# A change to a kernel

A Trainium2 kernel in raw Bass. Each change is traced through the code before it is run; then its result is given, and at the end why.

## The inputs

From the reference program:

~~~python
kernel_name = 'mk_flamingo_gated_d1_seqx_r4_4456f3'
~~~

The reference program's inputs, by name, type and shape:

~~~text
x: float32 [32, 112, 512]
ctx_512: float32 [32, 375, 128]
g_xattn: float32 [1]
g_ffn: float32 [1]
L0_xattn_Wq: float32 [2048, 512]
L0_xattn_w_kc_q: float32 [16, 128, 384]
L0_xattn_w_kc_kv: float32 [16, 128, 128]
L0_xattn_W_qr: float32 [16, 384, 64]
L0_xattn_W_kr: float32 [16, 128, 64]
L0_xattn_Wo: float32 [512, 2048]
L0_ffn_w1: float32 [2048, 512]
L0_ffn_w2: float32 [512, 2048]
~~~

## The kernel

This version passes the check below. Parts that the changes do not touch are left out, as marked.

~~~python
from contextlib import ExitStack
import numpy as np
import concourse.bass as bass
from concourse import mybir
F32 = mybir.dt.float32
BF16 = mybir.dt.bfloat16
F32R = mybir.dt.float32r
ALU = mybir.AluOpType
ACT = mybir.ActivationFunctionType
AX = mybir.AxisListType
P = 128
B, S, DM = 32, 112, 512
L, LJ = 375, 3
LP = L // LJ
H, K, DC, DQ, R = 16, 128, 128, 384, 64
HID = 2048
GB = 4
NG = B // GB
GT = GB * S
CH = 4
CW = CH * S
CPB = H // CH
NC = GB * CPB
# ... lines 24 to 33 left out
def shape_constants():
# ... lines 35 to 41 left out
    return {"cos_q": cq, "sin_q": sq, "cos_k": cos.reshape(LP, LJ, DC).astype(np.float32),
            "sin_k": sin.reshape(LP, LJ, DC).astype(np.float32), "identity": np.eye(P, dtype=np.float32)}
def program(nc, t):
    with ExitStack() as ctx:
# ... lines 46 to 48 left out
        gate_x = sb("gate_x", [P, 1])
        gate_f = sb("gate_f", [P, 1])
        bank = ctx.enter_context(nc.psum_tensor("bank", [P, 8, BANK], F32))
        with ExitStack() as inner:
# ... lines 53 to 59 left out
            with ExitStack() as s:
                prepare(nc, t, w, s, ident, gate_x, gate_f, bank)
# ... lines 62 to 66 left out
        halves = sb("halves", [S, B, 6])
        with ExitStack() as s:
            w = {"Wvo": s.enter_context(nc.sbuf_tensor("Wvo", [P, H, 2, DM], F32R))}
            attend(nc, t, w, s, ident, gate_x, halves, bank)
        with ExitStack() as inner:
# ... lines 72 to 81 left out
            with ExitStack() as s:
                ffn(nc, t, w, s, ident, stat, rstd, root, halves, bank)
def rstd_steps(nc, dve, act_root, done, stat, halves, rstd, root):
    v, y, r = root[:, 0, :], root[:, 1, :], root[:, 2, :]
    for b in range(B):
        last = nc.vector.bn_aggr(stat[:, b, :], halves[:, b, :])
    last.then_inc(done, 1)
    dve.wait_ge(done, 1)
    nc.vector.tensor_scalar(v, stat[:, :, 1], EPS, None, ALU.add).then_inc(done, 1)
# ... lines 91 to 93 left out
    nc.vector.tensor_tensor(r, v, r, ALU.mult).then_inc(done, 1)
    dve.wait_ge(done, 4)
    nc.vector.tensor_tensor(r, r, y, ALU.add).then_inc(done, 1)
    dve.wait_ge(done, 5)
    nc.vector.tensor_scalar(r, r, 0.5, None, ALU.mult).then_inc(done, 1)
# ... lines 99 to 101 left out
def prepare(nc, t, w, s, ident, gate_x, gate_f, bank):
    def sb(name, shape, dt=F32):
        return s.enter_context(nc.sbuf_tensor(name, shape, dt))
    def sem(name):
        return s.enter_context(nc.semaphore(name))
# ... lines 107 to 109 left out
    qr_in = sb("qr_in", [P, 2, 3, R])
    kr_in = sb("kr_in", [P, 2, R])
    kv_in = sb("kv_in", [P, 2, DC])
    woT = sb("woT", [P, DM])
    rT = sb("rT", [R, 2, DM])
# ... lines 115 to 117 left out
    halves = sb("x_halves", [S, GB, 6])
    stat = sb("x_stat_sb", [S, GB, 2])
    small = sb("x_small", [S, 4, GB])
    fixed_in, head_in = sem("fixed_in"), [sem("head_in0"), sem("head_in1")]
    x_got = [sem(f"x_got{i}") for i in range(GB)]
    stored, xT_kept = sem("wvo_stored"), sem("xT_kept")
    x_stat, x_step, x_rooted, normed, x_turned, x_high, x_read = (
        sem("x_stat"), sem("x_step"), sem("x_rooted"), sem("x_normed"), sem("x_turned"), sem("x_high"), sem("x_read"))
    turned, small_out, folded, head_done = sem("turned"), sem("small_out"), sem("folded"), sem("head_done")
    wq_high, wvo_high, kc_high, kc_done = sem("wq_high"), sem("wvo_high"), sem("kc_high"), sem("kc_done")
    wq_out, a_out, made = sem("wq_out"), sem("a_out"), sem("made")
# ... lines 129 to 131 left out
    def _(sp):
        sp.dma_start(ident[:, :], t["identity"][:, :]).then_inc(fixed_in, 16)
        sp.dma_start(gate_x[:, :], t["g_xattn"].rearrange("(a b) -> a b", a=1).to_broadcast((P, 1))).then_inc(fixed_in, 16)
        sp.dma_start(gate_f[:, :], t["g_ffn"].rearrange("(a b) -> a b", a=1).to_broadcast((P, 1))).then_inc(fixed_in, 16)
        def one(ap, h):
            return ap[bass.ds(h, 1), :, :].rearrange("a q r -> (a q) r")
        def load(hh, p):
# ... lines 139 to 141 left out
            row = bass.ds(h * K, K)
            sp.dma_start(wq_in[:, p, :], t["L0_xattn_Wq"][row, :]).then_inc(head_in[p], 16)
            sp.dma_start(wo_in[:, p, :, :], t["L0_xattn_Wo"].rearrange("(m p) k -> p m k", p=P)[:, :, row]).then_inc(head_in[p], 16)
            for j, p0, a, b in QPERM:
                sp.dma_start(qr_in[p0:p0 + b - a, p, j, :], t["L0_xattn_W_qr"][bass.ds(h, 1), a:b, :].rearrange("a q r -> (a q) r")).then_inc(head_in[p], 16)
                sp.dma_start(kc_in[:, p, j, p0:p0 + b - a], t["L0_xattn_w_kc_q"][bass.ds(h, 1), :, a:b].rearrange("a k q -> (a k) q")).then_inc(head_in[p], 16)
            sp.dma_start(kr_in[:, p, :], one(t["L0_xattn_W_kr"], h)).then_inc(head_in[p], 16)
            sp.dma_start(kv_in[:, p, :], one(t["L0_xattn_w_kc_kv"], h)).then_inc(head_in[p], 16)
        def store(h):
            sp.wait_ge(made, h + 2)
            sp.dma_start(t["wvo"][bass.ds(h, 1), :, :, :].rearrange("a p k d -> (a p) k d"), wvo[:, :, :].bitcast(F32)).then_inc(stored, 16)
        def store_rows(g):
            sp.wait_ge(x_read, g * GB + (GB + 2))
            sp.dma_start(t["xT"][bass.ds(g, 1), :, :].rearrange("a p c -> (a p) c"),
# ... lines 156 to 158 left out
        with sp.Fori(0, H // 2 - 1) as hh:
# ... lines 160 to 165 left out
        store_rows(NG - 1)
        sp.wait_ge(xT_kept, 16 * (NG + 1))
        sp.wait_ge(stored, 16 * (H + 1))
    @block.gpsimd
    def _(pool):
        def load_x(g, b):
            pool.wait_ge(x_turned, g * GB + (b + 1))
            pool.dma_start(rows[:, b, :], t["x"][bass.ds(g * GB + b, 1), :, :].rearrange("a s d -> (a s) d")).then_inc(x_got[b], 16)
        pool.sem_inc(kc_done, 2)
        for b in range(GB):
            load_x(0, b)
        def body(hh, more):
            for p in range(2):
                h = hh * 2 + p
                high, low = (w["Wkq"][:, part, bass.ds(h, 1), :, :].rearrange("p a j q -> p (a j) q") for part in range(2))
                pool.wait_ge(head_in[p], (hh + 1) * (16 * HEAD_DMAS))
                nc.gpsimd.tensor_copy(high, kc_in[:, p, :, :]).then_inc(kc_high, 1)
                pool.wait_ge(kc_high, h + 1)
                nc.gpsimd.tensor_tensor(low, kc_in[:, p, :, :], high.bitcast(F32), ALU.subtract).then_inc(kc_done, 1)
            if more:
                for b in range(GB):
                    load_x(hh + 1, b)
        with pool.Fori(0, NG - 1) as hh:
            body(hh, True)
        body(NG - 1, False)
    @block.tensor
    def _(pe):
        pe.wait_ge(fixed_in, 48)
        pe.sem_inc(head_done, 2)
        pe.sem_inc(x_turned, GB)
        with pe.Fori(0, H // 2) as hh:
            for p in range(2):
# ... lines 198 to 202 left out
                mm.then_inc(turned, 1)
                for i in range(KT):
                    nc.tensor.transpose(bank[:, 1, i * P:(i + 1) * P], wo_in[:, p, i, :], ident[:, :])
                for j in range(3):
                    nc.tensor.transpose(bank[0:R, 2, j * P:(j + 1) * P], qr_in[:, p, j, :], ident[:, :])
                nc.tensor.transpose(bank[0:R, 2, DQ:DQ + P], kr_in[:, p, :], ident[:, :]).then_inc(turned, 1)
                pe.wait_ge(small_out, h * 2 + 2)
                pe.wait_ge(a_out, h + 1)
                for j in range(3):
                    mm = nc.tensor.matmul(bank[:, 3, j * P:(j + 1) * P], rT[:, p, j * P:(j + 1) * P], rT[:, p, DQ:DQ + P], start=True, stop=True)
# ... lines 213 to 215 left out
            for b in range(GB):
                n = hh * GB + b
                pe.wait_ge(normed, n + 1)
                pe.wait_ge(x_read, n + 1)
                for i in range(KT):
                    mm = nc.tensor.transpose(bank[:, 5 + b % 2, i * S:(i + 1) * S], rows[:, b, i * P:(i + 1) * P], ident[0:S, 0:S])
                mm.then_inc(x_turned, 1)
    def wqT(part, h):
        return w["WqT"][:, part, bass.ds(h, 1), :, :].rearrange("p a t k -> p (a t k)")
    @block.scalar
    def _(act):
        act.wait_ge(fixed_in, 48)
        nc.scalar.activation(gate_x[:, :], gate_x[:, :], ACT.Tanh)
        nc.scalar.activation(gate_f[:, :], gate_f[:, :], ACT.Tanh)
        act.sem_inc(stored, 16)
        act.sem_inc(xT_kept, 16)
        with act.Fori(0, H // 2) as hh:
            for p in range(2):
# ... lines 234 to 239 stand in the diff
                act.wait_ge(stored, h * 16 + 16)
                nc.scalar.copy(wvo[:, 0, :], bank[:, 4, :]).then_inc(wvo_high, 1)
                if p == 0:
                    act.wait_ge(x_step, hh * 8 + 3)
                    nc.scalar.activation(small[:, 1, :], small[:, 0, :], ACT.Sqrt).then_inc(x_rooted, 1)
            act.wait_ge(xT_kept, hh * 16 + 16)
            for b in range(GB):
                act.wait_ge(x_turned, hh * GB + (b + 1 + GB))
                nc.scalar.copy(xT[:, 0, :, b, :], bank[:, 5 + b % 2, 0:GT].rearrange("p (t s) -> p t s", t=KT)).then_inc(x_high, 1)
    @block.vector
    def _(dve):
        dve.sem_inc(wq_out, 1)
        dve.sem_inc(a_out, 1)
        dve.sem_inc(made, 1)
        dve.sem_inc(x_read, 2)
        with dve.Fori(0, H // 2) as hh:
            for p in range(2):
                h = hh * 2 + p
# ... lines 258 to 264 stand in the diff
                nc.vector.tensor_tensor(wvo[:, 1, :], bank[:, 4, :], wvo[:, 0, :].bitcast(F32), ALU.subtract).then_inc(made, 1)
                if p == 0:
                    v, y, r = small[:, 0, :], small[:, 1, :], small[:, 2, :]
                    for b in range(GB):
                        dve.wait_ge(x_got[b], (hh + 1) * 16)
                        last = nc.vector.bn_stats(halves[:, b, :], rows[:, b, :])
                    last.then_inc(x_stat, 1)
                    dve.wait_ge(x_stat, hh + 1)
                    nc.vector.memset(v, EPS).then_inc(x_step, 1)
                    for b in range(GB):
                        last = nc.vector.bn_aggr(stat[:, b, :], halves[:, b, :])
                    last.then_inc(x_step, 1)
                    dve.wait_ge(x_step, hh * 8 + 2)
                    nc.vector.tensor_tensor(v, stat[:, :, 1], v, ALU.add).then_inc(x_step, 1)
            dve.wait_ge(x_rooted, hh + 1)
            nc.vector.reciprocal(r, y).then_inc(x_step, 1)
            dve.wait_ge(x_step, hh * 8 + 4)
            nc.vector.tensor_tensor(r, v, r, ALU.mult).then_inc(x_step, 1)
            dve.wait_ge(x_step, hh * 8 + 5)
            nc.vector.tensor_tensor(r, r, y, ALU.add).then_inc(x_step, 1)
            dve.wait_ge(x_step, hh * 8 + 6)
            nc.vector.tensor_scalar(r, r, 0.5, None, ALU.mult).then_inc(x_step, 1)
# ... lines 287 to 289 left out
            for b in range(GB):
                nc.vector.tensor_scalar(rows[:, b, :], rows[:, b, :], stat[:, b, 0:1], small[:, 3, b:b + 1],
                                        ALU.subtract, ALU.mult).then_inc(normed, 1)
# ... lines 293 to 296 left out
def project(nc, t, w, s, bank):
    def sb(name, shape, dt=F32):
        return s.enter_context(nc.sbuf_tensor(name, shape, dt))
    def sem(name):
        return s.enter_context(nc.semaphore(name))
# ... lines 302 to 307 left out
    table_in, xnT_got = sem("table_in"), sem("xnT_got")
    kept = [sem("absorbed_kept0"), sem("absorbed_kept1")]
    q_made, q_high_ready, qT_ready, big_made, swap_ready, part_done = (
        sem("q_made"), sem("q_high_ready"), sem("qT_ready"), sem("big_made"), sem("swap_ready"), sem("part_done"))
    summed, eff_made, eff_ready = sem("rope_summed"), sem("eff_made"), sem("eff_ready")
# ... lines 313 to 315 left out
    def _(sp):
        sp.dma_start(cos_q[:, :, :], t["cos_q"][:, :, :]).then_inc(table_in, 16)
        sp.dma_start(sin_q[:, :, :], t["sin_q"][:, :, :]).then_inc(table_in, 16)
        with sp.Fori(0, NG) as g:
            for h in range(H):
                sp.wait_ge(eff_ready, g * H + (h + 2))
                sp.dma_start(t["absorbed"][bass.ds(g * H + h, 1), :, :].rearrange("a p c -> (a p) c"),
                             absorbed[:, h % 2, :]).then_inc(kept[h % 2], 16)
        for q in range(2):
            sp.wait_ge(kept[q], 16 * (NG * H // 2 + 1))
    @block.gpsimd
    def _(pool):
        def load_rows(g):
            pool.dma_start(xnT[:, :, :, :, :].rearrange("p k t b s -> p (k t b s)"),
                           t["xT"][bass.ds(g, 1), :, :].rearrange("a p c -> (a p) c")).then_inc(xnT_got, 16)
        def body(g, more):
            for h in range(H):
                if more and h == H - 2:
                    pool.wait_ge(q_made, g * H + H)
                    load_rows(g + 1)
                r = rope[:, h % 2, :, :, :]
                for m, j in enumerate(ORDER):
                    pool.wait_ge(part_done, (g * H + h) * 3 + (m + 1))
                    nc.gpsimd.tensor_tensor(r[:, 0, j, :], r[:, 0, j, :], r[:, 1, j, :], ALU.add).then_inc(summed, 1)
        load_rows(0)
        with pool.Fori(0, NG - 1) as g:
            body(g, True)
        body(NG - 1, False)
    @block.tensor
    def _(pe):
# ... lines 346 to 373 left out
        with pe.Fori(0, NG) as g:
# ... lines 375 to 382 left out
    def _(act):
        act.sem_inc(eff_ready, 1)
        act.sem_inc(kept[0], 16)
        act.sem_inc(kept[1], 16)
        with act.Fori(0, NG) as g:
            for h in range(H + 3):
                if h < H:
# ... lines 390 to 392 left out
                    nc.scalar.copy(q_high[:, h % 2, :], bank[:, 6, 0:GT]).then_inc(q_high_ready, 1)
                if h >= 3:
# ... lines 395 to 397 left out
                    nc.scalar.copy(absorbed[:, k % 2, :], bank[:, 7, 0:GT]).then_inc(eff_ready, 1)
                if 1 <= h <= H:
                    k = h - 1
                    act.wait_ge(big_made, g * H + h)
                    nc.scalar.copy(rope[0:64, k % 2, 1, 1, :], bank[64:128, 3 * (k % 2) + 1, 0:GT])
                    nc.scalar.copy(rope[64:128, k % 2, 1, 1, :], bank[0:64, 3 * (k % 2) + 1, 0:GT]).then_inc(swap_ready, 1)
    @block.vector
    def _(dve):
        dve.sem_inc(qT_ready, 1)
# ... lines 407 to 409 left out
        def rotate(g, h):
# ... lines 411 to 414 left out
            def part(kind, j, src, tab):
                return nc.vector.tensor_tensor(r[:, kind, j:j + 1, :].rearrange("p j (b s) -> p j b s", b=GB),
                                               src, table(tab, j, j + 1, 1), ALU.mult)
# ... lines 418 to 424 left out
        with dve.Fori(0, NG) as g:
# ... lines 426 to 433 left out
def attend(nc, t, w, s, ident, gate_x, halves, bank):
    def sb(name, shape, dt=F32):
        return s.enter_context(nc.sbuf_tensor(name, shape, dt))
    def sem(name):
        return s.enter_context(nc.semaphore(name))
    cos_k, sin_k = sb("cos_k_sb", [LP, LJ, DC]), sb("sin_k_sb", [LP, LJ, DC])
# ... lines 440 to 444 left out
    kv_raw = sb("kv_raw", [LP, LJ, DC])
    kv_tmp = sb("kv_tmp", [LP, LJ, DC])
    kv_sb = sb("kv_sb", [LP, 2, LJ, DC + 1])
    kvT_parts = sb("kvT_parts", [P, 2, 2, LJ, LP], F32R)
    top3 = sb("top3", [LP, 2, CH, S])
    neg_max = sb("neg_max", [S, 2, CH])
    shift = sb("shift", [S, 2, CH, S], BF16)
    probs = sb("probs", [LP, 2, LJ, CW])
    ctx_n = sb("ctx_n", [S, 2, CH // 2, DC])
    r_sum = sb("r_sum", [S, 2, CH // 2])
    x_res = sb("x_res", [S, GB, DM])
    x1 = sb("x1_rows", [S, GB, DM])
    fixed_in, wvo_got, ones_set = sem("fixed_in2"), sem("wvo_got"), sem("ones_set")
    q_got = [sem(f"q_got{c}") for c in range(CPB)]
    q_high, q_ready = sem("q_part_high"), sem("q_part_ready")
    kv_got, kv_step, kv_ready = sem("kv_got"), sem("kv_step"), sem("kv_ready")
    kv_turned, kvT_high, kvT_ready = sem("kv_turned"), sem("kvT_high"), sem("kvT_ready")
    scored, top3_ready, top3_turned, max_ready, shift_ready, shifted = (
        sem("scored"), sem("top3_ready"), sem("top3_turned"), sem("max_ready"), sem("shift_ready"), sem("shifted"))
    probs_ready, ctx_made, sum_read, ctx_ready, ctx_turned, ctxT_ready = (
# ... lines 465 to 470 stand in the diff
    def score_tiles(i):
        return bank[0:LP, 3 * (i % 2):3 * (i % 2) + LJ, 0:CW]
    top3_T = bank[0:S, 7, 0:CH * P].rearrange("p (u l) -> p u l", u=CH)[:, :, 0:LP]
# ... lines 474 to 480 stand in the diff
        b, h = i // CPB, CH * (i % CPB)
        return QC[:, h:h + CH, b, :]
    def halves_of(i, e):
        b, h = i // CPB, CH * (i % CPB) + e * (CH // 2)
        return QC[:, h:h + CH // 2, b, :]
    def flat(ap):
        return ap.rearrange("p u s -> p (u s)")
    def groups(eng, body):
        with eng.Fori(0, NG - 1) as g:
            body(g, True)
        body(NG - 1, False)
    @block.sync
    def _(sp):
        def load_q(g, c):
            sp.dma_start(QC[:, c * CH:(c + 1) * CH, :, :].rearrange("p h b s -> p h (b s)"),
                         t["absorbed"][bass.ds(g * H + c * CH, CH), :, :].rearrange("h p c -> p h c")).then_inc(q_got[c], 16)
        def body(g, more):
            for b in range(GB):
                sp.wait_ge(x1_ready, g * GB + (b + 1))
                sp.dma_start(x_res[:, b, :], t["x"][bass.ds(g * GB + b, 1), :, :].rearrange(
                    "a s d -> (a s) d")).then_inc(res_got[b], 16)
            if more:
                for c in range(CPB):
                    sp.wait_ge(part_low, g * H + (c + 1) * CH)
                    load_q(g + 1, c)
            for b in range(GB):
                sp.wait_ge(x1_ready, g * GB + (b + 5))
                sp.dma_start(t["x1"][bass.ds(g * GB + b, 1), :, :].rearrange("a s d -> (a s) d"),
                             x1[:, b, :]).then_inc(x1_kept[b], 16)
        for tab, name in ((cos_k, "cos_k"), (sin_k, "sin_k")):
            sp.dma_start(tab[:, :, :], t[name][:, :, :]).then_inc(fixed_in, 16)
        for c in range(CPB):
            load_q(0, c)
        groups(sp, body)
        for q in range(GB):
            sp.wait_ge(x1_kept[q], 16 * (NG + 1))
    @block.gpsimd
    def _(pool):
        def load_kv(n):
            pool.dma_start(kv_raw[:, :, :], t["ctx_512"][bass.ds(n, 1), :, :].rearrange(
                "a (p j) d -> (a p) j d", j=LJ)).then_inc(kv_got, 16)
        def sines(n):
            pool.wait_ge(kv_got, n * 16 + 16)
            half = DC // 2
            nc.gpsimd.tensor_tensor(kv_tmp[:, :, 0:half], kv_raw[:, :, half:DC], sin_k[:, :, 0:half], ALU.mult)
            nc.gpsimd.tensor_tensor(kv_tmp[:, :, half:DC], kv_raw[:, :, 0:half], sin_k[:, :, half:DC], ALU.mult).then_inc(kv_step, 1)
        def cosines(n, q, load, wait=True):
            pool.wait_ge(kv_step, n * 2 + 1)
            nc.gpsimd.tensor_tensor(kv_raw[:, :, :], kv_raw[:, :, :], cos_k[:, :, :], ALU.mult).then_inc(kv_step, 1)
            pool.wait_ge(kv_step, n * 2 + 2)
            if wait:
                pool.wait_ge(ctx_made, n * CREDIT)
            nc.gpsimd.tensor_tensor(kv_sb[:, q, :, 0:DC], kv_raw[:, :, :], kv_tmp[:, :, :], ALU.add).then_inc(kv_ready, 1)
            if load:
                pool.wait_ge(kv_ready, n + 1)
                load_kv(n + 1)
        def q_rest(g, i):
            pool.wait_ge(q_high, g * NC + (i + 1))
            nc.gpsimd.tensor_tensor(q_parts[:, i % 2, 1, :, :], chunk(i), q_parts[:, i % 2, 0, :, :].bitcast(F32),
                                    ALU.subtract).then_inc(q_ready, 1)
        def body(g, more):
            for i in range(NC + 1):
                if i + 1 < NC:
                    q_rest(g, i + 1)
                if next_batch(i, more, 0):
                    sines(g * GB + (i // CPB + 1))
                if next_batch(i, more, 1):
# ... lines 548 to 553 stand in the diff
        pool.wait_ge(fixed_in, 32)
        nc.gpsimd.memset(kv_sb[:, :, :, DC:DC + 1], 1.0).then_inc(ones_set, 1)
        sines(0)
        cosines(0, 0, True, wait=False)
        q_rest(0, 0)
        groups(pool, body)
    @block.tensor
    def _(pe):
        pe.sem_inc(ctx_made, CREDIT)
        def turn_kv(g, b):
            pe.wait_ge(kv_ready, g * GB + (b + 1))
# ... lines 565 to 571 stand in the diff
                pe.wait_ge(kvT_ready, g * GB + (b + 1))
# ... lines 573 to 578 stand in the diff
                nc.tensor.matmul(out, k_high, c_high, start=True, stop=False, skip_group_check=True)
                nc.tensor.matmul(out, k_high, c_low, start=False, stop=False, skip_group_check=True)
                mm = nc.tensor.matmul(out, k_low, c_high, start=False, stop=False, skip_group_check=True)
# ... lines 582 to 588 stand in the diff
            for u in range(CH):
                mm = nc.tensor.transpose(top3_T[:, u, :], top3[:, i % 2, u, :], ident[0:LP, 0:LP])
            mm.then_inc(top3_turned, 1)
        def add_shift(g, i):
            pe.wait_ge(shift_ready, g * NC + (i + 1))
            for j in range(LJ):
                mm = nc.tensor.matmul(score_tiles(i)[:, j, :], ones_b[0:S, 0:LP], flat(shift[:, i % 2, :, :]),
                                      start=False, stop=True, skip_group_check=True)
            mm.then_inc(shifted, 1)
        def context(g, i, e):
            pe.wait_ge(probs_ready, g * NC + (i + 1))
            if 2 * i + e:
                pe.wait_ge(ctx_ready, g * (2 * NC) + (2 * i + e))
            for u in range(CH // 2):
                a = (e * (CH // 2) + u) * S
                for j in range(LJ):
                    mm = nc.tensor.matmul(ctx_out[:, u, :], probs[:, i % 2, j, a:a + S], kv_sb[:, (i // CPB) % 2, j, :],
                                          start=(j == 0), stop=(j == LJ - 1), skip_group_check=True)
            mm.then_inc(ctx_made, 1)
        def turn_context(g, i, e):
            n = 2 * i + e
            pe.wait_ge(ctx_ready, g * (2 * NC) + (n + 1))
            if n:
                pe.wait_ge(ctxT_ready, g * (2 * NC) + n)
            for u in range(CH // 2):
                mm = nc.tensor.transpose(bank[:, 7, u * S:(u + 1) * S], ctx_n[:, e, u, :], ident[0:S, 0:S])
            mm.then_inc(ctx_turned, 1)
# ... lines 616 to 627 stand in the diff
                if i < NC:
                    turn_max(g, i, more)
                if 2 <= i < NC + 2:
# ... lines 631 to 639 stand in the diff
                for m in range(KT):
                    high, low = (w["Wvo"][:, h, part, m * P:(m + 1) * P] for part in range(2))
                    c_high, c_low = (ctx_parts[:, h % 2, part, :] for part in range(2))
                    nc.tensor.matmul(bank[:, m, 0:GT], high, c_high, start=(h == 0), stop=False)
                    nc.tensor.matmul(bank[:, m, 0:GT], high, c_low, start=False, stop=False)
                    mm = nc.tensor.matmul(bank[:, m, 0:GT], low, c_high, start=False, stop=(h == H - 1))
                mm.then_inc(part_used, 1)
            mm = None
            pe.wait_ge(outT_ready, g * 2 + 2)
            for b in range(GB):
                for m in range(KT):
                    mm = nc.tensor.transpose(bank[0:S, 4 + b, m * P:(m + 1) * P], outT[:, m, b * S:(b + 1) * S], ident[:, :])
                mm.then_inc(out_turned, 1)
        pe.wait_ge(ones_set, 1)
        turn_kv(0, 0)
        groups(pe, body)
    @block.scalar
    def _(act):
        def kvT_lead(g, b):
            act.wait_ge(kv_turned, g * GB + (b + 1))
            nc.scalar.copy(kvT_parts[:, b % 2, 0, :, :], kvT_out).then_inc(kvT_high, 1)
        def q_lead(g, i):
            if i < CPB:
                act.wait_ge(q_got[i], g * 16 + 16)
            if i >= 2:
                act.wait_ge(scored, g * NC + (i - 1))
            nc.scalar.copy(q_parts[:, i % 2, 0, :, :], chunk(i)).then_inc(q_high, 1)
        def norm_context(g, i, e):
            n = 2 * i + e
            act.wait_ge(sum_read, g * (2 * NC) + (n + 1))
            if n >= 2:
                act.wait_ge(ctx_turned, g * (2 * NC) + (n - 1))
            for u in range(CH // 2):
                last = nc.scalar.activation(ctx_n[:, e, u, :], ctx_out[:, u, 0:DC], ACT.Copy, scale=r_sum[:, e, u:u + 1])
            last.then_inc(ctx_ready, 1)
        def copy_context(g, i, e):
            act.wait_ge(ctx_turned, g * (2 * NC) + (2 * i + e + 1))
            nc.scalar.copy(halves_of(i, e), bank[:, 7, 0:(CH // 2) * S].rearrange("p (h s) -> p h s", h=CH // 2)).then_inc(ctxT_ready, 1)
        def high(g, h):
            act.wait_ge(ctxT_ready, g * (2 * NC) + (2 * (NC - CPB) + h // (CH // 2) + 1))
            if h >= 2:
                act.wait_ge(part_used, g * H + (h - 1))
            nc.scalar.copy(ctx_parts[:, h % 2, 0, :], QC[:, h, :, :].rearrange("p b s -> p (b s)")).then_inc(part_high, 1)
        def body(g, more):
# ... lines 684 to 689 stand in the diff
                    norm_context(g, i - 2, 0)
                if 1 <= i <= NC:
                    k = i - 1
                    act.wait_ge(shifted, g * NC + (k + 1))
                    act.wait_ge(ctx_made, (g * NC + k) * 2 + (CREDIT - 2))
                    nc.scalar.activation(probs[:, k % 2, :, :], score_tiles(k), ACT.Exp).then_inc(probs_ready, 1)
# ... lines 696 to 720 stand in the diff
                                    ctx_parts[:, h % 2, 0, :].bitcast(F32), ALU.subtract).then_inc(part_low, 1)
        def kvT_rest(g, b):
            dve.wait_ge(kvT_high, g * GB + (b + 1))
            nc.vector.tensor_tensor(kvT_parts[:, b % 2, 1, :, :], kvT_out, kvT_parts[:, b % 2, 0, :, :].bitcast(F32),
                                    ALU.subtract).then_inc(kvT_ready, 1)
# ... lines 726 to 733 stand in the diff
                                            AX.X, ALU.max).then_inc(top3_ready, 1)
                if i >= 2:
                    invert(g, i - 2, 0)
                if i < NC:
                    dve.wait_ge(top3_turned, g * NC + (i + 1))
                    nc.vector.tensor_reduce(neg_max[:, i % 2, :], top3_T, AX.X, ALU.max, negate=True).then_inc(max_ready, 1)
                    dve.wait_ge(max_ready, g * NC + (i + 1))
                    if i >= 2:
                        dve.wait_ge(shifted, g * NC + (i - 1))
                    nc.vector.tensor_tensor(
                        shift[:, i % 2, :, :], ident[0:S, 0:S].rearrange("p (a s) -> p a s", a=1).to_broadcast((S, CH, S)),
                        neg_max[:, i % 2, :].rearrange("p (u a) -> p u a", a=1).to_broadcast((S, CH, S)),
# ... lines 746 to 770 stand in the diff
    def sem(name):
        return s.enter_context(nc.semaphore(name))
    IN = 4
    ident_b = sb("ident_b", [P, P], BF16)
    ones_f = sb("ones_f", [P, P])
    w_in = sb("w_in", [P, IN, HID])
    magnitude = sb("magnitude", [P, HID])
    low = sb("low", [P, 2, HID], BF16)
    tern = sb("tern", [P, 2, HID], BF16)
    total = sb("total", [P, IN, 1])
    scale = sb("scale", [P, IN, 3])
    diag = sb("diag", [P, 2, P])
    w_got = [sem(f"wg{i}") for i in range(IN)]
    summed, scale_step, low_ready, tern_ready, w_turned, w_out, row_made, row_out, ident_set = (
        sem("summed"), sem("scale_step"), sem("low_ready"), sem("tern_ready"), sem("w_turned"), sem("w_out"),
        sem("row_made"), sem("row_out"), sem("ident_set"))
    NT = KT + HT
    block = s.enter_context(nc.Block())
# ... lines 789 to 799 left out
    def _(pool):
        for n in range(NT):
# ... lines 802 to 805 left out
            nc.gpsimd.tensor_scalar(low[:, q, 0:width], w_in[:, n % IN, 0:width], scale[:, n % IN, 2:3], None,
                                    ALU.is_lt).then_inc(low_ready, 1)
    @block.vector
    def _(dve):
        nc.vector.memset(ones_f[:, :], 1.0)
        nc.vector.tensor_copy(ident_b[:, :], ident[:, :]).then_inc(ident_set, 1)
        for n in range(NT + 2):
            if n < NT:
                sc = scale[:, n % IN, :]
                dve.wait_ge(summed, n + 1)
                nc.vector.tensor_scalar(sc[:, 0:1], total[:, n % IN, :], 1.0 / tile_of(n)[0], 1e-5, ALU.mult, ALU.max).then_inc(scale_step, 1)
                dve.wait_ge(scale_step, 3 * n + 1)
                nc.vector.tensor_scalar(sc[:, 1:2], sc[:, 0:1], 0.5, None, ALU.mult).then_inc(scale_step, 1)
                nc.vector.tensor_scalar(sc[:, 2:3], sc[:, 0:1], -0.5, None, ALU.mult).then_inc(scale_step, 1)
            if 1 <= n <= NT:
# ... lines 821 to 824 left out
                nc.vector.tensor_scalar(diag[:, q, :], ident[:, :], scale[:, k % IN, 0:1], None, ALU.mult)
                dve.wait_ge(low_ready, k + 1)
                nc.vector.scalar_tensor_tensor(tern[:, q, 0:width], w_in[:, k % IN, 0:width], scale[:, k % IN, 1:2],
                                               low[:, q, 0:width], ALU.is_gt, ALU.subtract).then_inc(tern_ready, 1)
            if n >= 2:
# ... lines 830 to 832 left out
                if k < KT:
                    nc.vector.tensor_scalar(w["w2s"][:, k * P:(k + 1) * P], bank[:, 6 + q, 0:P], gate_f[:, :], None, ALU.mult).then_inc(row_out, 1)
# ... lines 835 to 851 left out
    def _(act):
        seen = 0
        for step in range(NT + 2):
# ... lines 855 to 867 left out
            if n < KT:
                for half in range(2):
                    last = nc.scalar.copy(w["w2T"][:, half * 8:half * 8 + 8, n * P:(n + 1) * P],
                                          bank[:, 3 * q + half, :].bitcast(BF16).rearrange("p (i c) -> p i c", c=P))
            else:
                m = n - KT
                last = nc.scalar.copy(w["w1T"][:, :, m * P:(m + 1) * P],
                                      bank[:, 3 * q, 0:BANK // 2].bitcast(BF16).rearrange("p (i c) -> p i c", c=P))
            last.then_inc(w_out, 1)
def ffn(nc, t, w, s, ident, stat, rstd, root, halves, bank):
    def sb(name, shape, dt=F32):
        return s.enter_context(nc.sbuf_tensor(name, shape, dt))
    def sem(name):
        return s.enter_context(nc.semaphore(name))
    RING = 4
    NQ = 4
    x1 = sb("x1_in", [S, RING, DM])
# ... lines 885 to 894 left out
    low = sb("minus_magic", [P, 1])
    x_got = [sem(f"f_xg{i}") for i in range(RING)]
    kept = [sem(f"f_k{i}") for i in range(RING)]
    root_done, root_step, shift_ready = sem("f_root_done"), sem("f_root_step"), sem("f_shift")
    y_ready, y_step, y_quant, y_turned, yT_ready = (
        sem("y_ready"), sem("y_step"), sem("y_quant"), sem("y_turned"), sem("yT_ready"))
    hid_made, hid_ready, gelu_done, h_maxed, h_step, h_quant, h_turned, hT_even, hT_odd = (
        sem("hid_made"), sem("hid_ready"), sem("gelu_done"), sem("h_maxed"), sem("h_step"), sem("h_quant"),
        sem("h_turned"), sem("hT_even"), sem("hT_odd"))
    z_made, z_ready, out_ready = sem("z_made"), sem("z_ready"), sem("out_ready")
    block = s.enter_context(nc.Block())
    def pipeline(eng, step):
        for o in range(-2, 1):
            step(0, o)
        with eng.Fori(0, 7) as i:
# ... lines 910 to 919 left out
    def rows(ap, n):
        return ap[bass.ds(n, 1), :, :].rearrange("a s d -> (a s) d")
# ... lines 922 to 924 left out
    def _(sp):
        def step(i, o):
            n = tile(i, o + 3)
            if n is not None:
                sp.wait_ge(out_ready, n + 1)
                sp.dma_start(x1[:, (o + 3) % RING, :], rows(t["x1"], n)).then_inc(x_got[(o + 3) % RING], 16)
# ... lines 931 to 935 left out
        sp.dma_start(x1[:, 0, :], rows(t["x1"], 0)).then_inc(x_got[0], 16)
# ... lines 937 to 940 left out
    def _(pool):
        pool.sem_inc(out_ready, 4)
        for q in range(RING):
            pool.sem_inc(kept[q], 16)
        def step(i, o):
            n, r = tile(i, o - 1), (o - 1) % RING
            if n is not None:
                pool.wait_ge(z_ready, n + 2)
                pool.wait_ge(kept[r], turn(i, o - 1) * 16)
                nc.gpsimd.tensor_tensor(out[:, r, :], z[:, (o - 1) % 2, :], x1[:, r, :], ALU.add).then_inc(out_ready, 1)
        pipeline(pool, step)
    @block.vector
    def _(dve):
        nc.vector.memset(low[:, :], -MAGIC).then_inc(shift_ready, 1)
        dve.sem_inc(yT_ready, 1)
        dve.sem_inc(hid_ready, 4)
        dve.sem_inc(hT_even, 1)
        dve.sem_inc(z_ready, 1)
        rstd_steps(nc, dve, root_done, root_step, stat, halves, rstd, root)
        nc.vector.scalar_tensor_tensor(shift[:, :], stat[:, :, 0], -1.0, rstd[:, :], ALU.mult, ALU.mult).then_inc(shift_ready, 1)
        def made(b, bo, q):
            dve.wait_ge(hid_made, b * NQ + (q + 1))
            nc.vector.scalar_tensor_tensor(hid[:, bo % 2, chunk(q)], bank[0:S, q, :], top[:, bo % RING, 1:2],
                                           w["w1s"][0:S, chunk(q)], ALU.mult, ALU.mult).then_inc(hid_ready, 1)
# ... lines 965 to 968 left out
        def turned(c, co, q):
# ... lines 970 to 972 left out
        def step(i, o):
# ... lines 974 to 980 left out
            if c is not None:
                turned(c, co, 0)
            if b is not None:
                maxed(b, bo, 1)
            if a is not None:
# ... lines 986 to 989 left out
                nc.vector.tensor_scalar(m[:, 1:2], m[:, 0:1], 1e-5, 1.0 / 127.0, ALU.max, ALU.mult).then_inc(y_step, 1)
                dve.wait_ge(y_step, a * 3 + 2)
                nc.vector.reciprocal(m[:, 2:3], m[:, 1:2]).then_inc(y_step, 1)
            if b is not None:
# ... lines 994 to 1000 left out
                nc.vector.tensor_scalar(m[:, 5:6], m[:, 4:5], 1e-5, 1.0 / 127.0, ALU.max, ALU.mult).then_inc(h_step, 1)
                dve.wait_ge(h_step, b * 3 + 2)
                nc.vector.reciprocal(m[:, 6:7], m[:, 5:6]).then_inc(h_step, 1)
            if c is not None:
                turned(c, co, 2)
# ... lines 1006 to 1009 left out
            if d is not None:
                dve.wait_ge(z_made, d + 1)
                dve.wait_ge(out_ready, d + 3)
                nc.vector.scalar_tensor_tensor(z[:, do % 2, :], bank[0:S, 7, :], h_top[:, do % RING, 5:6], w["w2s"][0:S, :],
                                               ALU.mult, ALU.mult).then_inc(z_ready, 1)
        pipeline(dve, step)
    @block.scalar
    def _(act):
        act.sem_inc(hT_odd, 1)
# ... lines 1019 to 1021 left out
        def quant(c, co, q):
# ... lines 1023 to 1025 left out
            nc.scalar.activation(part, part, ACT.Copy, bias=MAGIC, scale=h_top[:, co % RING, 6:7]).then_inc(h_quant, 1)
# ... lines 1027 to 1030 left out
        def turned(c, co, q):
            act.wait_ge(h_turned, c * NQ + (q + 1))
            nc.scalar.activation(hT[:, co % 2, 4 * q:4 * q + 4, :], bank[:, 5, 0:GT].rearrange("p (i s) -> p i s", i=4),
                                 ACT.Identity, bias=low[:, :]).then_inc(hT_odd, 1)
        def step(i, o):
# ... lines 1036 to 1039 left out
            for q in range(NQ):
# ... lines 1041 to 1044 left out
                if q == 1 and a is not None:
                    act.wait_ge(x_got[ao % RING], turn(i, ao) * 16)
                    nc.scalar.activation(y[:, ao % 2, :], x1[:, ao % RING, :], ACT.Identity, bias=shift[:, bass.ds(a, 1)],
                                         scale=rstd[:, bass.ds(a, 1)]).then_inc(y_ready, 1)
                if q == 2 and c is not None:
                    turned(c, co, 1)
            if a is not None:
                act.wait_ge(y_step, a * 3 + 3)
                nc.scalar.activation(y_q[:, ao % 2, :], y[:, ao % 2, :], ACT.Copy, bias=MAGIC,
                                     scale=top[:, ao % RING, 2:3]).then_inc(y_quant, 1)
            if c is not None:
                turned(c, co, 3)
# ... lines 1057 to 1109 left out
def kernel(**inputs):
# ... lines 1111 to 1120 left out
    t["absorbed"] = nc.dram_tensor("absorbed_scratch", (NG * H, P, GT), F32, kind="Internal").ap()
    t["xT"] = nc.dram_tensor("xT_scratch", (NG, P, 2 * KT * GT), F32, kind="Internal").ap()
    t["wvo"] = nc.dram_tensor("wvo_scratch", (H, P, 2, DM), F32, kind="Internal").ap()
    t["x1"] = nc.dram_tensor("x1_scratch", (B, S, DM), F32, kind="Internal").ap()
# ... lines 1125 to 1127 left out
~~~

## The check

Each version is built for the chip and then run in the instruction-level simulator with its race detector on. The run must end, and the outputs must be finite and agree with the reference within bounds. A version can fail by a data race, a semaphore race, a deadlock, NaN or inf, wrong values, a read of memory that it has not written, or a refusal by the build. The simulator fills memory that was never written with NaN and refuses most reads of bytes that still belong to an earlier tile.

## Change 1, to the kernel above

~~~diff
--- before.py
+++ after.py
@@ -234,6 +234,8 @@
                 h = hh * 2 + p
                 act.wait_ge(turned, h * 2 + 1)
                 nc.scalar.copy(wqT(0, h), bank[:, 0, :]).then_inc(wq_high, 1)
+                act.wait_ge(turned, h * 2 + 2)
+                nc.scalar.copy(rT[:, p, :], bank[0:R, 2, :]).then_inc(small_out, 1)
                 act.wait_ge(folded, h + 1)
                 nc.scalar.copy(w["A"][:, bass.ds(h, 1), :, :].rearrange("p a t k -> p (a t k)"), bank[:, 3, 0:DQ]).then_inc(a_out, 1)
                 act.wait_ge(head_done, h + 3)
@@ -258,7 +260,6 @@
                 dve.wait_ge(turned, h * 2 + 2)
                 dve.wait_ge(head_done, h + 2)
                 nc.vector.tensor_copy(woT[:, :], bank[:, 1, :]).then_inc(small_out, 1)
-                nc.vector.tensor_copy(rT[:, p, :], bank[0:R, 2, :]).then_inc(small_out, 1)
                 dve.wait_ge(wq_high, h + 1)
                 nc.vector.tensor_tensor(wqT(1, h), bank[:, 0, :], wqT(0, h).bitcast(F32), ALU.subtract).then_inc(wq_out, 1)
                 dve.wait_ge(wvo_high, h + 1)
@@ -465,6 +466,7 @@
         sem("probs_ready"), sem("ctx_made"), sem("sum_read"), sem("ctx_ready"), sem("ctx_turned"), sem("ctxT_ready"))
     part_high, part_low, part_used = sem("part_high"), sem("part_low"), sem("part_used")
     out_made, outT_ready, out_turned, x1_ready = sem("out_made"), sem("outT_ready"), sem("out_turned"), sem("x1_ready")
+    gated, measured = sem("gated"), sem("measured")
     res_got = [sem(f"rg{b}") for b in range(GB)]
     x1_kept = [sem(f"xk{b}") for b in range(GB)]
     block = s.enter_context(nc.Block())
@@ -474,7 +476,7 @@
     kvT_out = bank[:, 7, 0:L].rearrange("p (j l) -> p j l", j=LJ)
     ctx_out = bank[0:S, 6, 0:(CH // 2) * (DC + 1)].rearrange("p (u c) -> p u c", c=DC + 1)
     CREDIT = 2 * CPB
-    TURN = CPB - 2
+    TURN = CPB - 1
     def next_batch(i, more, step):
         return i < NC and i % CPB == step and (i < NC - CPB or more)
     def chunk(i):
@@ -548,6 +550,11 @@
                     cosines(g * GB + (i // CPB + 1), (i // CPB + 1) % 2, more or i // CPB < GB - 2)
             if more:
                 q_rest(g + 1, 0)
+            for b in range(GB):
+                pool.wait_ge(gated, g * GB + (b + 5))
+                pool.wait_ge(res_got[b], g * 16 + 16)
+                nc.gpsimd.tensor_tensor(x1[:, b, :], x1[:, b, :], x_res[:, b, :], ALU.add).then_inc(x1_ready, 1)
+        pool.sem_inc(x1_ready, 4)
         load_kv(0)
         for h in range(0, H, 4):
             pool.dma_start(w["Wvo"][:, h:h + 4, :, :], t["wvo"][h:h + 4].rearrange("h p k d -> p h k d")).then_inc(wvo_got, 16)
@@ -565,7 +572,7 @@
             for j in range(LJ):
                 mm = nc.tensor.transpose(kvT_out[:, j, :], kv_sb[:, b % 2, j, 0:DC], ident[0:LP, 0:LP])
             mm.then_inc(kv_turned, 1)
-        def score(g, i):
+        def score(g, i, more):
             b, c = i // CPB, i % CPB
             pe.wait_ge(q_ready, g * NC + (i + 1))
             if c == 0:
@@ -573,6 +580,9 @@
             if i >= 2:
                 pe.wait_ge(probs_ready, g * NC + (i - 1))
             for j in range(LJ):
+                if j == LJ - 1 and next_batch(i, more, TURN):
+                    pe.wait_ge(ctxT_ready, g * (2 * NC) + (2 * i - 5))
+                    turn_kv(g, b + 1)
                 out = score_tiles(i)[:, j, :]
                 k_high, k_low = (kvT_parts[:, b % 2, part, j, :] for part in range(2))
                 c_high, c_low = (flat(q_parts[:, i % 2, part, :, :]) for part in range(2))
@@ -582,7 +592,7 @@
             mm.then_inc(scored, 1)
         def turn_max(g, i, more):
             if i == 0:
-                pe.wait_ge(x1_ready, g * GB + GB)
+                pe.wait_ge(gated, g * GB + GB)
             pe.wait_ge(top3_ready, g * NC + (i + 1))
             if i >= 3:
                 pe.wait_ge(ctxT_ready, g * (2 * NC) + (2 * i - 4))
@@ -616,12 +626,12 @@
         def body(g, more):
             for i in range(NC + 3):
                 if i < NC:
-                    score(g, i)
+                    score(g, i, more)
                 if 2 <= i < NC + 2:
                     context(g, i - 2, 0)
                 if i >= 3:
-                    if next_batch(i - 1, more, TURN):
-                        pe.wait_ge(kvT_ready, g * GB + ((i - 1) // CPB + 2))
+                    if next_batch(i, more, TURN):
+                        pe.wait_ge(kvT_ready, g * GB + (i // CPB + 2))
                     turn_context(g, i - 3, 1)
                 if 1 <= i <= NC:
                     add_shift(g, i - 1)
@@ -631,9 +641,6 @@
                     context(g, i - 2, 1)
                     pe.wait_ge(max_ready, g * NC + min(i + 1, NC))
                     turn_context(g, i - 2, 0)
-                if next_batch(i, more, TURN):
-                    pe.wait_ge(ctxT_ready, g * (2 * NC) + (2 * i - 3))
-                    turn_kv(g, i // CPB + 1)
             pe.wait_ge(wvo_got, 16 * (H // 4))
             for h in range(H):
                 pe.wait_ge(part_low, g * H + (h + 1))
@@ -684,6 +691,8 @@
             for i in range(NC + 3):
                 if i + 1 < NC:
                     q_lead(g, i + 1)
+                if next_batch(i, more, TURN):
+                    kvT_lead(g, i // CPB + 1)
                 if i >= 3:
                     copy_context(g, i - 3, 1)
                 if 2 <= i < NC + 2:
@@ -696,25 +705,30 @@
                 if 2 <= i < NC + 2:
                     norm_context(g, i - 2, 1)
                     copy_context(g, i - 2, 0)
-                if next_batch(i, more, TURN):
-                    kvT_lead(g, i // CPB + 1)
                 if i > NC:
                     high(g, i - NC - 1)
             for h in range(2, H):
                 high(g, h)
-            if more:
-                q_lead(g + 1, 0)
+                if more and h == H - 3:
+                    q_lead(g + 1, 0)
             act.wait_ge(part_used, g * H + H)
             nc.scalar.copy(outT[:, 0:2, :], bank[:, 0:2, 0:GT]).then_inc(outT_ready, 1)
+            for b in range(GB):
+                n = g * GB + b
+                act.wait_ge(out_turned, n + 1)
+                act.wait_ge(measured, n + 1)
+                act.wait_ge(x1_kept[b], g * 16 + 16)
+                nc.scalar.activation(x1[:, b, :], bank[0:S, 4 + b, :], ACT.Copy, scale=gate_x[0:S, :]).then_inc(gated, 1)
+        act.sem_inc(gated, 4)
+        for b in range(GB):
+            act.sem_inc(x1_kept[b], 16)
         kvT_lead(0, 0)
         q_lead(0, 0)
         groups(act, body)
     @block.vector
     def _(dve):
         nc.vector.memset(ones_b[:, :], 1.0)
-        dve.sem_inc(x1_ready, 4)
-        for b in range(GB):
-            dve.sem_inc(x1_kept[b], 16)
+        dve.sem_inc(measured, 4)
         def low(g, h):
             dve.wait_ge(part_high, g * H + (h + 1))
             nc.vector.tensor_tensor(ctx_parts[:, h % 2, 1, :], QC[:, h, :, :].rearrange("p b s -> p (b s)"),
@@ -726,8 +740,14 @@
         def invert(g, i, e):
             dve.wait_ge(ctx_made, g * (2 * NC) + (2 * i + e + 1 + CREDIT))
             nc.vector.reciprocal(r_sum[:, e, :], ctx_out[:, :, DC]).then_inc(sum_read, 1)
-        def body(g, more):
+        def measure(g, b):
+            dve.wait_ge(x1_ready, g * GB + (b + 1))
+            nc.vector.bn_stats(halves[:, bass.ds(g * GB + (b - GB), 1), :].rearrange("p a c -> p (a c)"),
+                               x1[:, b, :]).then_inc(measured, 1)
+        def body(g, more, after):
             for i in range(NC + 2):
+                if next_batch(i, more, TURN):
+                    kvT_rest(g, i // CPB + 1)
                 if i < NC:
                     dve.wait_ge(scored, g * NC + (i + 1))
                     nc.vector.tensor_reduce(flat(top3[:, i % 2, :, :]), score_tiles(i).rearrange("p j c -> p c j"),
@@ -746,25 +766,19 @@
                         ALU.mult).then_inc(shift_ready, 1)
                 if i >= 2:
                     invert(g, i - 2, 1)
-                if next_batch(i, more, TURN):
-                    kvT_rest(g, i // CPB + 1)
-            for h in range(2):
-                low(g, h)
-            for h in range(2, H):
+                if after and CPB <= i < CPB + GB:
+                    measure(g, i - CPB)
+            for h in range(H):
                 low(g, h)
             dve.wait_ge(part_used, g * H + H)
             nc.vector.tensor_copy(outT[:, 2:4, :], bank[:, 2:4, 0:GT]).then_inc(outT_ready, 1)
-            for b in range(GB):
-                n = g * GB + b
-                dve.wait_ge(out_turned, n + 1)
-                dve.wait_ge(res_got[b], g * 16 + 16)
-                dve.wait_ge(x1_kept[b], g * 16 + 16)
-                nc.vector.scalar_tensor_tensor(x1[:, b, :], bank[0:S, 4 + b, :], gate_x[0:S, :], x_res[:, b, :],
-                                               ALU.mult, ALU.add).then_inc(x1_ready, 1)
-                dve.wait_ge(x1_ready, n + 5)
-                nc.vector.bn_stats(halves[:, bass.ds(n, 1), :].rearrange("p a c -> p (a c)"), x1[:, b, :])
         kvT_rest(0, 0)
-        groups(dve, body)
+        body(0, True, False)
+        with dve.Fori(1, NG - 1) as g:
+            body(g, True, True)
+        body(NG - 1, False, True)
+        for b in range(GB):
+            measure(NG, b)
 def quantise(nc, t, w, s, ident, gate_f, bank):
     def sb(name, shape, dt=F32):
         return s.enter_context(nc.sbuf_tensor(name, shape, dt))
~~~

### Trace

1. The diff in order.
   - prepare, scalar and vector: the copy of bank 2 into `rT[:, p, :]` moves from vector to scalar; `small_out` now has two incrementers.
   - attend: new semaphores `gated` and `measured`; `TURN` goes from 2 to 3 (CPB = 4, NC = 16).
   - gpsimd: adds `x_res` into `x1`, increments `x1_ready`, and gives its initial 4.
   - tensor: `turn_kv` moves inside `score` before j = 2 (bank 7); `turn_max` waits on `gated`; the `kvT_ready` wait shifts from i-1 to i.
   - scalar: `kvT_lead` goes early in the trip; `q_lead(g+1, 0)` moves to h = 13; the gate multiply reads banks 4..7 into `x1`; initial `gated` 4 and `x1_kept` 16.
   - vector: `kvT_rest` goes early; `measure` runs one group late; group 0 is peeled and a tail is added.

2. `rT` write-after-read. Could scalar overwrite `rT[:, p]` while head h-2 still reads it? The removed copy stood behind `dve.wait_ge(head_done, h + 2)`. Scalar, in the trip before, ran `act.wait_ge(head_done, h + 3)` with its own h, which is h+2 for the present head. With the initial 2, h heads are complete, so the same guard holds. For heads 0 and 1 nothing was read before.

3. `small_out`. PE waits for 2h+2, from one vector and one scalar increment per head. Could head h+1's increment stand in for a missing one? Both copies need `turned` ≥ 2h+4, which PE raises only after it passed head h's wait. The value 2h+2 therefore means both copies. Scalar waits for `turned` 2h+2, which in the printed lines comes from transposes right after `turned` 2h+1; lines 198 to 202 are left out. Scalar reads bank 2 while vector reads bank 1, different banks, and bank 0's two readers are split by `wq_high`. The operands are an fp32 PSUM read and an SBUF write, legal on scalar.

4. Bank 7 before `turn_kv` at i. PE trip i-1 ends with the `max_ready` wait of i, then `turn_context(i - 3, 0)`, n = 2i-6. Its reader is scalar's `copy_context(i - 3, 0)`, bringing `ctxT_ready` to 2i-5 within the group. The new wait is `g * (2 * NC) + (2 * i - 5)`: 1 at i = 3, 9 at i = 7, 25 at i = 15. These are exactly the last reader. The `top3_T` reader is covered by `max_ready`.

5. Bank 7 after `turn_kv`. The next writer is `turn_context(i - 3, 1)`, behind `kvT_ready` ≥ g*4 + i//4 + 2. At g = 0, i = 3 that is 2: one from the initial `kvT_rest(0, 0)`, one from batch 1. At i = 15 it is g*4+5, which `score(g+1, 0)` also needs. Vector's `kvT_rest` follows scalar by `kvT_high`, so the two readers do not overlap.

6. Does the turn inside `score` make a cycle? At i = 3, PE stops at j = 2 until `ctxT_ready` is 1. Scalar supplies it at the end of trip 2, needing `shifted` 2, `sum_read` 2 and `ctx_turned` 1, all from PE trip 2 and vector trip 2. Vector trip 2 needs `scored` 3 only. In trip 3 scalar runs `q_lead(4)` (needs `scored` 3), then `kvT_lead`, then `copy_context(0, 1)`. Vector runs `kvT_rest` first, before waiting for `scored` 4. PE finishes the score, then `context(1, 0)`, then the kvT wait, so nothing is circular.

7. `kv_ready` at that place: gpsimd makes batch b+1 at i = 4b+1, before `q_rest(4b+3)`, which `score(4b+3)` already waited for. Its `ctx_made` wait of 8(b+1), with credit 8, needs batches through b-1, completed in PE trip 4b+1. Slot (b+1)%2 of `kvT_parts` was last read by `score(4b-1)`; the Trainium skill's TensorE page says matmuls complete in program order, and scalar writes only after `kv_turned`. The inner `mm` is local, and the outer one is reassigned at j = 2.

8. `x1` hand-offs. For g = 0, b = 0: `gated` is 4 initially and scalar makes 5; gpsimd waits for 5 and `res_got` 16, adds, and `x1_ready` goes 4 to 5; SP stores at 5. Group 1's first overwrite waits for `measured` ≥ 5 and `x1_kept[0]` ≥ 32. `measure(1, 0)` waits for `x1_ready` 5 and raises `measured` to 5. Reader, store and writer are all ordered. At g = 7, b = 3, gpsimd waits for 36, and the tail `measure(8, 3)` waits for `x1_ready` 36. It writes row 31 of `halves`.

9. `x_res` reload: SP waits for `x1_ready` g*4+b+1, now raised by gpsimd, the actual reader. At g = 0 the initial 4 admits all four loads. SP's final wait for 144 on `x1_kept` is 16 initial plus eight stores. The initial increment precedes scalar's own wait, hence every store.

10. Does delayed measuring deadlock? Vector trip 4 of group g waits for group g-1's add. Gpsimd does those adds before `q_rest(g, 1)`, and they need only `gated` and `res_got`, reached before scalar enters group g. Earlier, `q_rest(g, 0)` needs `q_lead(g, 0)` at h = 13, which needs `q_got[0]`; SP loads that after `part_low` for heads 0..3, all finished by then. No loop.

11. Early `q_lead(g+1, 0)`: it writes `q_parts` slot 0, last read by `score(14)`. Scalar passed the `shifted` waits for 14 and 15 long before, so those matmuls are done. The gpsimd read of that slot preceded `q_ready`.

12. Banks 4..7 at the group boundary. Scalar may still be reading them while PE starts `score(g+1, 0)`, which uses banks 0..2. Bank 7 and banks 3..5 come only after `pe.wait_ge(gated, g * GB + GB)` in `turn_max(0)`. At g = 1 that is 8, meaning all four gate reads are done. Banks 0..3 were released by `outT_ready`.

13. Waits vector lost: `out_turned`, `res_got`, `x1_kept` and `x1_ready` went with the block. Vector's next-group writes to `top3`, `shift` and `ctx_parts` still stand behind `part_used` 16(g+1), after PE's reads of those buffers. `outT` is rewritten only after the next group's `part_used`, when the transposes are past.

14. Operands: `gate_x[0:S, :]` as a per-partition scale with Copy has the same form as `r_sum` in `norm_context`. The gpsimd add touches SBUF only. The index `g * GB + (b - GB)` is g*4-4 at b = 0; the loop starts at 1, so it is 0..20, in range. Arithmetic is still gate times attention plus x.

15. Forecast: no fault was found. The riskiest new access is `turn_kv` into bank 7 in mid-score, closed by the wait for 2i-5 before it and the `kvT_ready` wait after it. A small doubt remains over the negative offset in a loop index and the lines left out. The version should pass.

Verdict before the run: it passes the check (chance of passing: 86 in 100).

### Result

The version passed the check.

## Why change 1 passed

A near version deadlocked:

~~~text
DeadlockException: Deadlock detected!
simulate(): machine quiescent with 40 timeline(s) still parked — deadlock:
  core 0 I-2470: parked on SemWait { wait: SyncWait { sync_type: semaphore, id: 173, ant_name: Some("x1_ready"), wait_mode: sem_ge_reg, wait_value: None, wait_reg: Some("SP_tmp_2467") }, receive_overhead_ns: 0 }
  core 0 I-2718: parked on SemWait { wait: SyncWait { sync_type: semaphore, id: 174, ant_name: Some("gated"), wait_mode: sem_ge_reg, wait_value: None, wait_reg: Some("Pool_tmp_2697") }, receive_overhead_ns: 8 }
[cut]
~~~

From that version to this one:

~~~diff
--- before.py
+++ after.py
@@ -710,6 +710,8 @@
             for h in range(2, H):
                 high(g, h)
-            if more:
-                q_lead(g + 1, 0)
+                if more and h == H - 3:
+                    q_lead(g + 1, 0)
+            act.wait_ge(part_used, g * H + H)
+            nc.scalar.copy(outT[:, 0:2, :], bank[:, 0:2, 0:GT]).then_inc(outT_ready, 1)
             for b in range(GB):
                 n = g * GB + b
@@ -718,6 +720,4 @@
                 act.wait_ge(x1_kept[b], g * 16 + 16)
                 nc.scalar.activation(x1[:, b, :], bank[0:S, 4 + b, :], ACT.Copy, scale=gate_x[0:S, :]).then_inc(gated, 1)
-            act.wait_ge(part_used, g * H + H)
-            nc.scalar.copy(outT[:, 0:2, :], bank[:, 0:2, 0:GT]).then_inc(outT_ready, 1)
         act.sem_inc(gated, 4)
         for b in range(GB):
@@ -769,7 +769,5 @@
                 if after and CPB <= i < CPB + GB:
                     measure(g, i - CPB)
-            for h in range(2):
-                low(g, h)
-            for h in range(2, H):
+            for h in range(H):
                 low(g, h)
             dve.wait_ge(part_used, g * H + H)
~~~

The place most easily broken is scalar's group tail. Scalar makes half of `outT`, as it did before, and now also reads banks 4 to 7, which PE fills from `outT`. PE runs `pe.wait_ge(outT_ready, g * 2 + 2)` before any transpose that raises `out_turned`. That count needs one increment from vector and one from scalar. Here `nc.scalar.copy(outT[:, 0:2, :], ...)` stands before the loop with `act.wait_ge(out_turned, n + 1)`, so PE can start.

The near version put that copy after the loop. In group 0 scalar then waits for `out_turned` 1, PE has `outT_ready` at most 1 of the 2 it needs, and the missing increment lies behind scalar's own wait. `gated` stays at its initial 4, so the gpsimd wait for 5 never ends, and `x1_ready` also stays at 4, which stops SP's store wait for 5. The message shows both: I-2718 on `gated` and I-2470 on `x1_ready`. Their register values and the scalar and PE entries are not printed, but the code closes the cycle already in group 0.

Before the change, vector did the gating after its own `outT` copy, and scalar's tail had no `out_turned` wait. The rule comes from the code: one in-order stream must issue what its later wait depends on.

On a chip. No chip run of this version is shown, and a pass in the simulator leaves that open.

The trace in hindsight. The forecast was right, but no step traced the order that decided it. Step 10 took the adds' needs as `gated` and `res_got`, "reached before scalar enters group g", without following `gated` back through `out_turned` and `outT_ready` to scalar's own copy. Step 12 used `outT_ready` only for the release of banks 0..3.

Step 6 is false in "Vector trip 2 needs `scored` 3 only": at g = 0 that trip also waits for `top3_turned` 3, `max_ready` 3, `shifted` 1 and `ctx_made` 9 and 10. PE trip 2 or earlier supplies all but `max_ready`, which is vector's own, so its conclusion holds.

Step 3 leaned on left-out lines. The pass settles step 15's doubt about the negative offset in the simulator.

To carry over. When work that waits for PE moves onto an engine that also produces PE's input, check that the producing instruction comes earlier in that engine's stream than the wait, by following the semaphore back to its first increment.
